# A change to a kernel

A Trainium2 kernel in raw Bass. Each change is traced through the code before it is run; then its result is given, and at the end why.

## The inputs

From the reference program:

~~~python
kernel_name = 'mk_flamingo_gated_d4_seqx_r8_6b99dd'
~~~

The reference program's inputs, by name, type and shape:

~~~text
x: float32 [8, 256, 128]
ctx_1024: float32 [8, 512, 128]
itok_BxS_8_8191: int32 [8, 256]
itok_BxS2_1_8191: int32 [8, 512]
mask_BxSxS2_if1: int32 [8, 256, 512]
mask_SxS2_bk0: bool [256, 512]
mask_BxS2_bk1: bool [8, 512]
g_xattn: float32 [4]
g_ffn: float32 [4]
L0_xattn_Wq: float32 [128, 128]
L0_xattn_bq: float32 [128]
L0_xattn_Wk: float32 [128, 128]
L0_xattn_bk: float32 [128]
L0_xattn_Wv: float32 [128, 128]
L0_xattn_bv: float32 [128]
L0_xattn_Wo: float32 [128, 128]
L0_xattn_bo: float32 [128]
L0_ffn_Wg: float32 [128, 8]
L0_ffn_W1: float32 [8, 128, 512]
L0_ffn_b1: float32 [8, 512]
L0_ffn_W2: float32 [8, 512, 128]
L0_ffn_b2: float32 [8, 128]
L1_xattn_w_query: float32 [128, 16, 64]
L1_xattn_b_query: float32 [16, 1, 64]
L1_xattn_w_value: float32 [128, 16, 64]
L1_xattn_b_value: float32 [16, 1, 64]
L1_xattn_w_key: float32 [128, 16, 64]
L1_xattn_b_key: float32 [16, 1, 64]
L1_xattn_w_projection: float32 [16, 128, 64]
L1_xattn_b_projection: float32 [1, 128]
L1_ffn_rhs: float32 [128, 128]
L2_xattn_W_q: float32 [128, 128]
L2_xattn_W_k: float32 [128, 128]
L2_xattn_W_v: float32 [128, 128]
L2_xattn_W_o: float32 [128, 128]
L2_ffn_router_W: float32 [128, 15]
L2_ffn_router_b: float32 [15]
L2_ffn_sW1: float32 [128, 128]
L2_ffn_sb1: float32 [128]
L2_ffn_sW2: float32 [128, 128]
L2_ffn_sb2: float32 [128]
L2_ffn_eW1: float32 [15, 128, 128]
L2_ffn_eb1: float32 [15, 128]
L2_ffn_eW2: float32 [15, 128, 128]
L2_ffn_eb2: float32 [15, 128]
L3_xattn_Wq: float32 [128, 128]
L3_xattn_bq: float32 [128]
L3_xattn_Wk: float32 [128, 128]
L3_xattn_bk: float32 [128]
L3_xattn_Wv: float32 [128, 128]
L3_xattn_bv: float32 [128]
L3_xattn_Wo: float32 [128, 128]
L3_xattn_bo: float32 [128]
L3_ffn_weight: float32 [128, 128]
L3_ffn_bias: float32 [128]
~~~

## The kernel

This version passes the check below. Parts that the changes do not touch are left out, as marked.

~~~python
from contextlib import ExitStack
import numpy as np
import concourse.bass as bass
from concourse import mybir
P = 128
B, S, S2, D = 8, 256, 512, 128
NTILE = B * S // P
QT = S // P
KT = S2 // P
CHUNK = 512
NCHUNK = B * S // CHUNK
HEADS = 16
# ... lines 13 to 22 left out
class Phase:
# ... lines 24 to 31 left out
    def sb(self, name, shape, dt=F32):
        return self.stack.enter_context(self.nc.sbuf_tensor(f"{self.name}_{name}", shape, dt))
    def ps(self, name, shape, dt=F32):
        return self.stack.enter_context(self.nc.psum_tensor(f"{self.name}_{name}", shape, dt))
    def sem(self, name):
        handle = self.nc.alloc_semaphore(f"{self.name}_{name}")
        Phase.used.append(handle)
        return handle
# ... lines 40 to 49 left out
def load_phase(nc, io, res):
    with Phase(nc, "load") as ph:
# ... lines 52 to 54 left out
        res.qkv_in, res.ctx_in = ph.sem("qkv_in"), [ph.sem(f"ctx_in{i}") for i in range(CTX_LOADS)]
        x_in = [ph.sem(f"x_in{c}") for c in range(NCHUNK)]
        stats_done, aggr_done, zeroed = ph.sem("stats_done"), ph.sem("aggr_done"), ph.sem("zeroed")
# ... lines 58 to 99 left out
def norm_phase(nc, io, res, name, transposed=True):
# ... lines 101 to 179 left out
def attend_layer0(nc, io, res, Q, K, V, O, scale):
# ... lines 181 to 185 left out
    rows = L0_GROUPS * L0_HEADS
# ... lines 187 to 403 left out
def project_out(nc, io, res, ph, O, wo_name, bo_name, gate):
# ... lines 405 to 410 left out
    stats_done, aggr_done, zeroed = ph.sem("stats_done"), ph.sem("aggr_done"), ph.sem("zeroed")
# ... lines 412 to 455 left out
def experts(nc, io, res, name, E, H, act_fn, weights, biases, out_bias, combine, router, beside):
# ... lines 457 to 459 left out
    with Phase(nc, name) as ph:
        router = router(ph)
        ahead = beside(ph)
# ... lines 463 to 586 left out
        self.io, self.res, self.E, self.top_k, self.w_name, self.b_name = io, res, E, top_k, w_name, b_name
# ... lines 588 to 594 left out
        self.w_in, self.logits, self.biased, self.topped, self.shifted, self.exped, self.summed, self.inverted, self.normed = (
            ph.sem(n) for n in ("router_in", "logits", "biased", "topped", "shifted", "exped", "summed", "inverted", "normed"))
# ... lines 597 to 604 left out
        res, b_name = self.res, self.b_name
# ... lines 606 to 667 left out
        row = outer.sb("row", [P, 2, NTILE], I32)
# ... lines 669 to 672 left out
def queue_up(nc, io, res, ph, val, idxf, onehot, xn_dram, weight, row, token):
# ... lines 674 to 684 left out
    first, pair, inv = ph.sb("first", [P, E]), ph.sb("pair", [P, NTILE]), ph.sb("inv", [P, NTILE])
# ... lines 686 to 691 left out
    const_in, xn_out = ph.sem("const_in"), ph.sem("xn_out")
# ... lines 693 to 790 left out
def queued_experts(nc, io, res, xn_dram, weight, row, token):
# ... lines 792 to 795 left out
    with Phase(nc, "f0e") as ph:
# ... lines 797 to 813 left out
        added, zeroed, stats_done, aggr_done = ph.sem("added"), ph.sem("zeroed"), ph.sem("stats_done"), ph.sem("aggr_done")
        with ph.block() as block:
            @block.sync
            def _(sp):
# ... lines 818 to 826 left out
                sp.wait_ge(zeroed, 2)
# ... lines 828 to 886 left out
            def _(dve):
# ... lines 888 to 892 left out
                for b in range(2):
                    dve.memset(b2[b][:], 0.0).then_inc(zeroed, 1)
# ... lines 895 to 902 left out
                for t in range(NTILE):
                    for k in range(2):
# ... lines 905 to 909 left out
                        dve.scalar_tensor_tensor(res.X[:, t, :], yg[:, t, k, :], weight[:, k, t:t + 1], res.X[:, t, :],
                                                 ALU.mult, ALU.add).then_inc(added, 1)
# ... lines 912 to 914 left out
class SharedRouter(Router):
    def __init__(self, ph, io, res, combine):
        super().__init__(ph, io, res, 15, 3, "L2_router_W", "L2_router_b")
        self.combine = combine
        self.mask = ph.sb("mask", [P, NTILE, 15])
        self.shared_done, self.step = ph.sem("shared_done"), ph.sem("route_step")
    def shared(self, dve):
        dve.tensor_copy(self.combine[:, 0, :], self.res.gates[:, 6:7].to_broadcast([P, NTILE])).then_inc(self.shared_done, 1)
        dve.wait_ge(self.shared_done, 1)
    def vector(self, dve):
        super().vector(dve)
        mask, onehot, step = self.mask, self.onehot, self.step
        dve.tensor_tensor(mask[:], onehot[:, 0], onehot[:, 1], ALU.add).then_inc(step, 1)
        dve.wait_ge(step, 1)
        dve.tensor_tensor(mask[:], mask[:], onehot[:, 2], ALU.add).then_inc(step, 1)
        dve.wait_ge(step, 2)
        dve.scalar_tensor_tensor(self.combine[:, 1:, :].rearrange("p e t -> p t e"), mask[:], self.res.gates[:, 6:7], self.prob[:],
# ... lines 932 to 938 left out
                router=lambda ph: SharedRouter(ph, io, res, combine),
                beside=lambda ph: MaskConstants(ph, res.narrow, io))
HEAD_E = D // HEADS
# ... lines 942 to 948 stand in the diff
SLOT = HEAD_E + 1
QUAD = 4
QUADS = HEADS // QUAD
HALF = HEADS // 2
class LayerTwo:
    name, weights, keys, q_bias = "a2", "L2", 0, False
    scale = 1.0 / float(np.sqrt(HEAD_E))
    gate, sink, slopes = 2, 1.0, True
class LayerThree:
# ... lines 958 to 971 stand in the diff
        self.pos_scr = nc.dram_tensor("pos_parts", [B, 3, S2], BF16).ap()
    def add_masks(self, ph):
        self.tri, self.triT = ph.sb("tri", [P, QT, S2], BF16), ph.sb("triT", [P, KT, S], BF16)
        self.padT, self.pad = ph.sb("padT", [P, B, KT]), ph.sb("pad", [P, B, S2], BF16)
class NarrowConstants:
# ... lines 977 to 987 stand in the diff
        sp.dma_start(self.pos[:], io["key_pos"]).then_inc(self.const_in, 16)
        sp.dma_start(self.slopes[:], io["c_slopes"]).then_inc(self.const_in, 16)
        for i, w in enumerate(("L2", "L3")):
            for tile, name in ((nb.wq, "_WqT"), (nb.wv, "_WvT"), (nb.wo, "_WoT")):
                sp.dma_start(tile[i][:], io[w + name]).then_inc(self.weights_in, 16)
        sp.dma_start(nb.bq[:], io["L3_bq"].unsqueeze(1)).then_inc(self.weights_in, 16)
        sp.dma_start(nb.bv[:], io["L3_bv"].unsqueeze(1)).then_inc(self.weights_in, 16)
        sp.dma_start(nb.bo[:], io["L3_bo"].unsqueeze(0)).then_inc(self.weights_in, 16)
# ... lines 996 to 1010 stand in the diff
        act.wait_ge(self.slopes_cut, 1)
    def vector(self, dve):
        p0, p1, p2 = (self.pos_parts[:, k, :] for k in range(3))
        cut = self.pos_cut
        dve.wait_ge(self.const_in, 32)
# ... lines 1016 to 1020 left out
        dve.wait_ge(cut, 3)
        dve.tensor_copy(p1, self.posr[:]).then_inc(cut, 1)
        dve.wait_ge(cut, 4)
# ... lines 1024 to 1034 stand in the diff
                pool.memset(heads, 1.0).then_inc(self.ones_set, 1)
        pool.wait_ge(self.ones_set, 2 * RING)
class MaskConstants:
    def __init__(self, ph, nb, io):
        self.nb, self.io = nb, io
        self.tri_i, self.triT_i = ph.sb("tri_i", [P, QT, S2], U8), ph.sb("triT_i", [P, KT, S], U8)
        self.padT_i, self.pad_i = ph.sb("padT_i", [P, B, KT], U8), ph.sb("pad_i", [P, B, S2], U8)
        self.mask_in, self.mask_done = ph.sem("mask_in"), ph.sem("mask_done")
    def gpsimd(self, pool):
        nb, io = self.nb, self.io
        pool.dma_start(self.tri_i[:], io["tri"].rearrange("(t p) k -> p t k", p=P)).then_inc(self.mask_in, 16)
        pool.dma_start(self.triT_i[:], io["triT"].rearrange("(t p) q -> p t q", p=P)).then_inc(self.mask_in, 16)
# ... lines 1047 to 1053 stand in the diff
        pool.tensor_scalar(nb.triT[:], self.triT_i[:], BIG, None, ALU.mult).then_inc(self.mask_done, 1)
        pool.tensor_copy(nb.padT[:], self.padT_i[:]).then_inc(self.mask_done, 1)
# ... lines 1056 to 1062 stand in the diff
        nb = res.narrow
        k_op, q_op, values, wq, wv, wo = nb.k_op, nb.q_op, nb.values, nb.wq[cfg.keys], nb.wv[cfg.keys], nb.wo[cfg.keys]
        bias_row, bqs = ph.sb("bias_row", [1, D]), ph.sb("bqs", [P, 1])
# ... lines 1066 to 1068 left out
        cT = [ph.sb(f"cT{i}", [P, S2]) for i in range(RING)]
        madd = [ph.sb(f"madd{i}", [P, QT, S2], BF16) for i in range(RING)]
        maddT = [ph.sb(f"maddT{i}", [P, KT, S], BF16) for i in range(RING)]
# ... lines 1072 to 1078 stand in the diff
        AT = ph.sb("AT", [P, S])
        junk = [ph.sb(f"junk{i}", [P, S2], BF16) for i in range(2)]
        carrier = [ph.sb(f"carrier{i}", [P, 1]) for i in range(2)]
        if cfg.slopes:
            mask_i = [ph.sb(f"mask{i}", [P, QT, S2], I32) for i in range(RING)]
            maskT_i = [ph.sb(f"maskT{i}", [P, KT, S], I32) for i in range(RING)]
        else:
# ... lines 1086 to 1101 stand in the diff
        v_made, v_out = ph.sem("v_made"), ph.sem("v_out")
        scored, exped, weighted = ph.sem("scored"), ph.sem("exped"), ph.sem("weighted")
        out_read, out_turned, den_done, rec_done, normed = (ph.sem(n) for n in ("out_read", "out_turned", "den_done", "rec_done", "normed"))
# ... lines 1105 to 1116 left out
        with ph.block() as block:
            @block.sync
            def _(sp):
                def load_masks(u, r):
                    if cfg.slopes:
                        one = bass.ds(u, 1)
                        sp.dma_start(mask_i[r][:], io["mask"][one].rearrange("o (t p) k -> p (o t) k", p=P)).then_inc(mask_in[r], 16)
                        sp.dma_start(maskT_i[r][:], io["maskT"][one].rearrange("o (t p) q -> p (o t) q", p=P)).then_inc(mask_in[r], 16)
                def load_keys(u, r):
# ... lines 1126 to 1145 stand in the diff
                    for b in range(2):
                        for part in range(3):
                            sp.dma_start(qs[2 * n + b, :, part].rearrange("j e t q -> j (e t) q"),
                                         y_parts[n][:, part, b * S:(b + 1) * S]).then_inc(stored[min(n, 1)], 16)
                def maxima(v, r, half):
                    sp.wait_ge(max_split, (2 * v + half + 1) * n_split)
# ... lines 1152 to 1159 stand in the diff
                store_queries(0)
                sp.wait_ge(stored[0], n_stores)
                load_queries(0, 0)
# ... lines 1163 to 1167 left out
                sp.wait_ge(stored[1], n_stores * (NCHUNK - 1))
                maxima(0, 0, 0)
                maxima(0, 0, 1)
                with sp.Fori(0, (B - 2) // RING) as i:
                    for k in range(RING):
                        v, r = RING * i + 2 + k, (2 + k) % RING
                        sp.wait_ge(exped, (v - 2) * HEADS + 1)
# ... lines 1175 to 1182 left out
            def _(pool):
                def masks(u, r, turn, first):
                    if cfg.slopes:
                        pool.wait_ge(mask_in[r], 32 * (turn + 1))
                    if not first:
                        pool.wait_ge(exped, (u - RING + 1) * HEADS)
                    if cfg.slopes:
                        pool.tensor_scalar(madd[r][:], mask_i[r][:], 0.0, -BIG, ALU.is_equal, ALU.mult).then_inc(masked, 1)
                        pool.tensor_scalar(maddT[r][:], maskT_i[r][:], 0.0, -BIG, ALU.is_equal, ALU.mult).then_inc(masked, 1)
                    else:
                        pool.tensor_copy(padT_now[r][:], padT[:, bass.ds(u, 1), :].rearrange("p o k -> p (o k)")).then_inc(pad_taken, 1)
                        pool.tensor_tensor(madd[r][:], tri[:], pad[:, bass.ds(u, 1), :].to_broadcast([P, QT, S2]), ALU.mult).then_inc(pad_mixed, 1)
                        pool.wait_ge(pad_mixed, u + 1)
                        pool.tensor_scalar(madd[r][:], madd[r][:], BIG, None, ALU.subtract).then_inc(masked, 1)
                        pool.wait_ge(pad_taken, u + 1)
                        for t in range(KT):
                            last = pool.tensor_scalar(maddT[r][:, t, :], triT[:, t, :], padT_now[r][:, t:t + 1], BIG, ALU.mult, ALU.subtract)
                        last.then_inc(masked, 1)
# ... lines 1201 to 1208 left out
            def _(pe):
                for n in range(NCHUNK):
                    if n >= 2:
                        pe.wait_ge(biased, n - 1)
                    pe.matmul(psM[n % 2][:], wq[:], res.xnT[:, n * CHUNK:(n + 1) * CHUNK], start=True, stop=True).then_inc(query_made, 1)
                if cfg.q_bias:
                    pe.matmul(psX[0:1, 0:D], nb.bv[:], wo[:], start=True, stop=True).then_inc(bias_made, 1)
# ... lines 1216 to 1228 left out
                def project(u):
                    pe.wait_ge(back_copied, u + 1)
                    for t in range(QT):
                        y = psX[:, t * P:(t + 1) * P]
                        if cfg.q_bias:
                            if t == 0:
                                pe.wait_ge(row_done, 1)
# ... lines 1236 to 1262 stand in the diff
                        if quad == 0 and not first:
                            pe.wait_ge(out_read, w)
# ... lines 1265 to 1271 stand in the diff
                        last.then_inc(weighted, 1)
                def step(v, r, turn, inner=False):
                    take_max, take_exp, finish = inner or v < B, inner or v >= 1, inner or v >= 2
                    before, first = (r - 1) % RING, not inner and v <= 1
                    if take_max:
                        pe.wait_ge(loaded[r], 16 * n_loads * (turn + 1))
                    if take_exp:
# ... lines 1279 to 1292 stand in the diff
                        if quad < 0 and finish:
                            weigh(v - 2, (r - 2) % RING, QUADS - 1, t, False)
                        if take_exp and s == MAX_SLOTS[1]:
                            turn_maxima(v - 1, before, 1)
# ... lines 1297 to 1304 left out
                        if take_max:
# ... lines 1306 to 1311 left out
                            if s == V_SLOT:
                                pe.wait_ge(max_split, 2 * n_split * v + n_split)
                                for t in range(KT):
# ... lines 1315 to 1317 left out
                for t in range(KT):
# ... lines 1319 to 1324 left out
            def _(act):
                if cfg.q_bias:
                    act.wait_ge(bias_scaled, 1)
                for n in range(NCHUNK):
# ... lines 1329 to 1331 left out
                    act.activation(y[n % 2][:], psM[n % 2][:], ACT.Identity, bias=bqs[:] if cfg.q_bias else 0.0, scale=cfg.scale).then_inc(biased, 1)
                def read_out(u):
                    act.wait_ge(weighted, (u + 1) * QUADS)
                    act.copy(OT[:], psO[:]).then_inc(out_read, 1)
                def copy_back(u):
                    act.wait_ge(back_turned, u + 1)
                    act.copy(AT[:], psX[:, 0:S]).then_inc(back_copied, 1)
                def copy_values(v, r):
                    act.wait_ge(v_made, v + 1)
                    for s in range(2):
                        act.copy(values[r][:].rearrange("p k (g s j) m -> p (k g) s j m", g=2, s=2)[:, :, s, :, s * SLOT:s * SLOT + HEAD_E],
                                 psX[:].rearrange("p (n s j c) -> p n s j c", s=2, j=4, c=HEAD_E)[:, :, s]).then_inc(v_out, 1)
                def step(v, r, turn, inner=False):
                    take_max, take_exp, finish = inner or v < B, inner or v >= 1, inner or v >= 2
                    for s in range(HEADS):
                        if take_exp:
                            n = (v - 1) * HEADS + s
# ... lines 1349 to 1355 stand in the diff
                            if s == BACK_SLOT:
                                copy_back(v - 2)
                        if take_max and s == V_SLOT:
# ... lines 1359 to 1363 left out
            def _(dve):
                if cfg.q_bias:
                    dve.tensor_scalar(bqs[:], nb.bq[:], cfg.scale, None, ALU.mult).then_inc(bias_scaled, 1)
# ... lines 1367 to 1376 left out
                if cfg.q_bias:
                    dve.wait_ge(bias_made, 1)
                    dve.tensor_tensor(bias_row[:], psX[0:1, 0:D], nb.bo[:], ALU.add).then_inc(row_done, 1)
                def normalise(u):
                    dve.wait_ge(out_turned, u + 1)
                    turned = psX[:].rearrange("p (n j m) -> p n j m", n=4, j=4)
                    dve.tensor_scalar(den[:], turned[:, :, :, HEAD_E:2 * SLOT:SLOT], cfg.sink, None, ALU.add).then_inc(den_done, 1)
# ... lines 1384 to 1386 left out
                    for s in range(2):
                        dve.tensor_tensor(A[:].rearrange("p t (g s j c) -> p (t g) s j c", g=2, s=2, j=4)[:, :, s],
                                          turned[:, :, :, s * SLOT:s * SLOT + HEAD_E],
                                          rec[:, :, :, s:s + 1].to_broadcast([P, 4, 4, HEAD_E]), ALU.mult).then_inc(normed, 1)
                def add(u):
# ... lines 1392 to 1403 stand in the diff
                    dve.wait_ge(max_turned, 2 * v + half + 1)
                    m, parts = psX[0:HALF * QT, 0:P], max_parts[half]
                    dve.tensor_scalar(parts[:, 0, :], m, -1.0, None, ALU.mult).then_inc(max_split, 1)
# ... lines 1407 to 1412 left out
                def step(v, r, turn, inner=False):
                    take_max, take_exp, finish = inner or v < B, inner or v >= 1, inner or v >= 2
                    if take_max:
                        dve.wait_ge(masked, 2 * v + 1)
                    for s in range(HEADS):
# ... lines 1418 to 1421 left out
                        if take_max:
                            maximum(v, r, s)
                        if take_exp and s == MAX_SLOTS[1]:
                            if inner or v >= 2:
                                dve.wait_ge(max_in[1], 96 * (v - 1))
                            split_max(v - 1, 1)
                        if finish:
                            if s == OUT_SLOT:
                                normalise(v - 2)
                            if s == PROJECT_SLOT:
                                add(v - 2)
                        if take_max and s == MAX_SLOTS[0]:
                            if inner or v >= 1:
                                dve.wait_ge(max_in[0], 96 * v)
# ... lines 1436 to 1438 left out
                add(B - 1)
# ... lines 1440 to 1443 left out
WIDE_V = HEADS * WIDE_E
W_PAIRS = HEADS // 2
VC = WIDE_V // CHUNK
def layer1_attention(nc, io, res):
    halves = 2
    with Phase(nc, "a1") as ph:
# ... lines 1450 to 1452 left out
        q_op = [ph.sb(f"q_op{i}", [P, HEADS, S]) for i in range(RING)]
        q_b = [ph.sb(f"q_b{i}", [P, S], BF16) for i in range(4)]
        values = [ph.sb(f"values{i}", [P, KT, WIDE_V]) for i in range(RING)]
        max_row = [ph.sb(f"max_row{i}", [P, HEADS * S], BF16) for i in range(RING)]
        mx = [ph.sb(f"mx{i}", [P, HEADS * QT]) for i in range(RING)]
        max_b = [ph.sb(f"max_b{i}", [HALF * QT, P], BF16) for i in range(2)]
        probs = [ph.sb(f"probs{i}", [P, KT, S]) for i in range(4)]
# ... lines 1460 to 1463 left out
        psM = [ph.ps(f"psM{i}", [P, S2]) for i in range(2)]
        psE = [ph.ps(f"psE{i}", [P, 2, S]) for i in range(halves)]
        psO = ph.ps("psO", [P, 2, S])
        psQ = [ph.ps(f"psQ{i}", [P, CHUNK]) for i in range(2)]
        psY = ph.ps("psY", [P, CHUNK])
        loaded = [ph.sem(f"loaded{i}") for i in range(RING)]
        cast, zeroed, q_cast = ph.sem("cast"), ph.sem("zeroed"), ph.sem("q_cast")
        q_made, q_out = ph.sem("q_made"), ph.sem("q_out")
        max_scored, max_read = ph.sem("max_scored"), ph.sem("max_read")
        max_turned, max_cast = ph.sem("max_turned"), ph.sem("max_cast")
        max_in = [ph.sem(f"max_in{i}") for i in range(2)]
        v_made, v_out = ph.sem("v_made"), ph.sem("v_out")
        scored, exped, weighted = ph.sem("scored"), ph.sem("exped"), ph.sem("weighted")
# ... lines 1477 to 1480 left out
        n_v = KT * VC
# ... lines 1482 to 1490 left out
        with ph.block() as block:
            @block.sync
            def _(sp):
                def load(u, r):
                    sp.dma_start(cT[r][:], io["ctxT"][:, bass.ds(u * S2, S2)]).then_inc(loaded[r], 16)
                def maxima(v, r, half):
                    sp.wait_ge(max_cast, 2 * v + half + 1)
                    sp.dma_start(max_row[r][0:1, half * HALF * S:(half + 1) * HALF * S].rearrange("o (n q) -> o n q", q=P), max_b[half][:]).then_inc(max_in[half], 16)
                load(0, 0)
                load(1, 1)
                sp.wait_ge(zeroed, RING)
# ... lines 1502 to 1513 left out
            def _(pool):
                for r in range(RING):
                    pool.memset(max_row[r][:], 0.0).then_inc(zeroed, 1)
                def heads(w, first):
                    for h in range(HEADS):
                        n = w * HEADS + h
                        pool.wait_ge(exped, (n + 1) * halves)
                        pool.tensor_tensor(half_sum[h % 2][:], probs[h % 4][:, 0:2, :], probs[h % 4][:, 2:4, :], ALU.add).then_inc(halved, 1)
# ... lines 1522 to 1524 left out
                        pool.tensor_tensor(key_sum[h % 4][:], half_sum[h % 2][:, 0, :], half_sum[h % 2][:, 1, :], ALU.add).then_inc(summed, 1)
                heads(0, True)
                with pool.Fori(1, B) as w:
                    heads(w, False)
            @block.tensor
            def _(pe):
# ... lines 1531 to 1534 left out
                def maximum(v, r, h, t, first):
                    n = QT * h + t
                    pe.wait_ge(q_cast, v * HEADS + h + 1)
                    if not (first and n < 2):
                        pe.wait_ge(max_read, v * HEADS * QT + n - 1)
                    pe.matmul(psM[t][:], q_b[h % 4][:, t * P:(t + 1) * P], cTb[r][:], start=True, stop=True).then_inc(max_scored, 1)
                def turn_maxima(v, r, half):
                    pe.wait_ge(max_read, (v * HEADS + (half + 1) * HALF) * QT)
                    pe.transpose(psY[0:HALF * QT, 0:P], mx[r][:, half * HALF * QT:(half + 1) * HALF * QT], res.ident[:]).then_inc(max_turned, 1)
                def score(w, r, h, half, first):
                    if h % HALF == 0 and half == 0:
                        pe.wait_ge(max_in[h // HALF], 16 * (w + 1))
                    if not (first and h == 0):
                        pe.wait_ge(exped, (w * HEADS + h - 1) * halves + half + 1)
                    for t in range(2):
                        k = (2 * half + t) * P
                        pe.matmul(psE[half][:, t, :], cT[r][:, k:k + P], q_op[r][:, h, :], start=(t == 0), stop=False, skip_group_check=True)
                    pe.matmul(psE[half][:], res.onesb[:], max_row[r][:, h * S:(h + 1) * S].unsqueeze(1).to_broadcast([P, 2, S]),
                              start=False, stop=True, skip_group_check=True).then_inc(scored, 1)
# ... lines 1554 to 1581 left out
                def step(v, r, turn, inner=False):
                    take_max, take_exp, finish = inner or v < B, inner or v >= 1, inner or v >= 2
                    first, before = not inner and v <= 1, (r - 1) % RING
# ... lines 1585 to 1634 left out
            def _(act):
# ... lines 1636 to 1641 left out
                def step(v, r, turn, inner=False):
                    take_max, take_exp = inner or v < B, inner or v >= 1
# ... lines 1644 to 1664 left out
            def _(dve):
# ... lines 1666 to 1670 left out
                def cast_maxima(v, half, again):
                    dve.wait_ge(max_turned, 2 * v + half + 1)
                    if again:
                        dve.wait_ge(max_in[half], 16 * v)
                    dve.tensor_scalar(max_b[half][:], psY[0:HALF * QT, 0:P], -1.0, None, ALU.mult).then_inc(max_cast, 1)
                def add(u):
                    dve.wait_ge(projected, u + 1)
                    x = res.X[:, bass.ds(u * QT, QT), :].rearrange("p t d -> p (t d)")
                    dve.scalar_tensor_tensor(x, psY[:, 0:S], res.gates[:, 1:2], x, ALU.mult, ALU.add).then_inc(added, 1)
                def step(v, r, turn, inner=False):
                    take_max, take_exp, finish = inner or v < B, inner or v >= 1, inner or v >= 2
                    first = not inner and v == 0
                    if take_max:
                        dve.wait_ge(loaded[r], 16 * (turn + 1))
                        dve.tensor_copy(cTb[r][:], cT[r][:]).then_inc(cast, 1)
                    for s in range(HEADS):
# ... lines 1687 to 1690 left out
                        if finish and s == OUT_SLOT:
                            add(v - 2)
                        if take_max:
                            for t in range(QT):
                                n = QT * s + t
                                dve.wait_ge(max_scored, v * HEADS * QT + n + 1)
                                dve.tensor_reduce(mx[r][:, n:n + 1], psM[t][:], AX.X, ALU.max).then_inc(max_read, 1)
                            if s == MAX_SLOTS[0]:
                                cast_maxima(v, 0, not first)
                        if take_exp and s == MAX_SLOTS[1]:
                            cast_maxima(v - 1, 1, inner or v >= 2)
                        if take_exp and s >= 3 and s % 2 == 1:
# ... lines 1703 to 1707 left out
                add(B - 1)
# ... lines 1709 to 1713 left out
def layer1_int8(nc, io, res):
    with Phase(nc, "q1") as ph:
        ahead = NarrowConstants(ph, res.narrow)
# ... lines 1717 to 1726 left out
        psW = ph.ps("psW", [P, CHUNK])
        psT = [ph.ps(f"psT{i}", [P, CHUNK]) for i in range(2)]
        psY = [ph.ps(f"psY{i}", [P, 4, D]) for i in range(2)]
# ... lines 1730 to 1732 left out
        with ph.block() as block:
            @block.sync
            def _(sp):
                sp.dma_start(wT[:], io["L1_rhsT"]).then_inc(w_in, 16)
                ahead.sync(sp, io)
            @block.gpsimd
            def _(pool):
                ahead.gpsimd(pool)
            @block.vector
            def _(dve):
# ... lines 1743 to 1754 left out
                dve.tensor_scalar(wr[:], wT[:], w_inv[:], ROUND, ALU.mult, ALU.add).then_inc(step, 1)
# ... lines 1756 to 1759 left out
                for c in range(NCHUNK):
                    four = xr[:, 4 * c:4 * c + 4, :]
                    for t in range(4 * c, 4 * c + 4):
                        dve.tensor_scalar(xr[:, t, :], res.xn[:, t, :], x_inv[:, t:t + 1], ROUND, ALU.mult, ALU.add).then_inc(x_step, 1)
# ... lines 1764 to 1771 left out
                ahead.vector(dve)
                dve.wait_ge(w_copied, 2)
                for c in range(NCHUNK):
# ... lines 1775 to 1779 left out
                    for k in range(4):
                        t = 4 * c + k
                        dve.wait_ge(scaled, t + 1)
                        dve.tensor_tensor(res.X[:, t, :], res.X[:, t, :], tmp[t % 4][:], ALU.add).then_inc(added, 1)
# ... lines 1784 to 1787 left out
            def _(pe):
# ... lines 1789 to 1800 left out
                for c in range(NCHUNK):
# ... lines 1802 to 1806 left out
                    for k in range(4):
                        t = 4 * c + k
                        last = pe.matmul(psY[c % 2][:, k, :], xq[:, t * P:(t + 1) * P], wq[:], start=True, stop=True)
# ... lines 1810 to 1816 stand in the diff
                ahead.scalar(act)
def layer3_ternary(nc, io, res):
    with Phase(nc, "q3") as ph:
# ... lines 1820 to 1830 left out
        psS = ph.ps("psS", [P, CHUNK])
        psT = [ph.ps(f"psT{i}", [P, CHUNK]) for i in range(2)]
        psY = [ph.ps(f"psY{i}", [P, 4, D]) for i in range(2)]
# ... lines 1834 to 1837 left out
        with ph.block() as block:
# ... lines 1839 to 1843 left out
            def _(dve):
                dve.tensor_reduce(x_abs[:], res.xn[:], AX.XY, ALU.max, apply_absolute_value=True).then_inc(x_reduced, 1)
                dve.wait_ge(w_in, 32)
                dve.tensor_reduce(w_abs[:], w[:], AX.X, ALU.add, apply_absolute_value=True).then_inc(w_reduced, 1)
# ... lines 1848 to 1862 left out
                dve.tensor_scalar(xr[:], res.xn[:], x_inv[:], ROUND, ALU.mult, ALU.add).then_inc(step, 1)
# ... lines 1864 to 1867 left out
                for c in range(NCHUNK):
                    dve.wait_ge(made, c + 1)
                    for k in range(4):
                        t = 4 * c + k
                        dve.scalar_tensor_tensor(tmp[k % 2][:], psY[c % 2][:, k, :], out_scale[:], bias[:],
                                                 ALU.mult, ALU.add).then_inc(scaled, 1)
                        dve.wait_ge(scaled, t + 1)
                        dve.tensor_tensor(res.X[:, t, :], res.X[:, t, :], tmp[k % 2][:], ALU.add).then_inc(added, 1)
# ... lines 1876 to 1901 left out
            def _(act):
                for c in range(NCHUNK):
                    act.wait_ge(turned, c + 1)
                    act.copy(xq[:, c * CHUNK:(c + 1) * CHUNK], psT[c % 2][:]).then_inc(copied, 1)
def more_layouts(a, io):
# ... lines 1907 to 1920 left out
    io["mask"] = a["mask_BxSxS2_if1"]
# ... lines 1922 to 1925 left out
    io["padT"] = np.ascontiguousarray(a["mask_BxS2_bk1"].reshape(B, KT, P).transpose(2, 0, 1))
    ratio = 2.0 ** (-8.0 / HEADS)
    rest = np.array([ratio ** i for i in range(1, HEADS + 1)], np.float32)
    io["c_slopes"] = np.zeros((9, HEADS, S), np.float32)
# ... lines 1930 to 1933 left out
    io["c_slopes"] = io["c_slopes"].reshape(9, PAIRS, 2, S).transpose(0, 2, 1, 3).reshape(9, HEADS, S)
# ... lines 1935 to 1941 left out
def build(nc, io):
    res = Resident()
    with Phase(nc, "res") as ph:
        res.X = ph.sb("X", [P, NTILE, D])
        res.xn = ph.sb("xn", [P, NTILE, D])
        res.xnT = ph.sb("xnT", [P, NTILE * P])
        res.stats, res.mv = ph.sb("stats", [P, NTILE, 6]), ph.sb("mv", [P, NTILE, 2])
        res.gates = ph.sb("gates", [P, 8])
        res.ident = ph.sb("ident", [P, P])
        res.identb = ph.sb("identb", [P, P], BF16)
        res.ones = ph.sb("ones", [P, P])
        res.onesb = ph.sb("onesb", [P, P], BF16)
        with Phase(nc, "ahead") as pa:
# ... lines 1955 to 1959 left out
            res.keys = [nc.dram_tensor(f"keys{i}", [B, 2, 3, HEAD_E, PAIRS, S2], BF16).ap() for i in (2, 3)]
# ... lines 1961 to 2021 left out
~~~

## The check

Each version is built for the chip and then run in the instruction-level simulator with its race detector on. The run must end, and the outputs must be finite and agree with the reference within bounds. A version can fail by a data race, a semaphore race, a deadlock, NaN or inf, wrong values, a read of memory that it has not written, or a refusal by the build. The simulator fills memory that was never written with NaN and refuses most reads of bytes that still belong to an earlier tile. The race detector takes semaphore waits and drains, with what follows from them, as order. Queue order serves between TensorE's matmuls and transposes, except in the row-tile case below; on another engine it does not order a compute instruction's write after an earlier compute instruction's read, whatever the distance. It also counts as data races, when nothing orders them, two engines on one PSUM bank and 32-partition quadrant, reads included; two matmuls from different row tiles of one tiling mode into one bank and quadrant; and two Pool instructions in which different Q7 cores both read or both write the same 16 partitions, the cores being counted from each operand's start partition. A wait on an engine's compute instruction covers its earlier compute instructions. Most reads of SBUF or PSUM bytes last written under another tensor's name are refused, padding included.

## Change 1, to the kernel above

~~~diff
--- before.py
+++ after.py
@@ -942,7 +942,7 @@
 PAIRS = HEADS // 2
 COMBOS = ((0, 0), (0, 1), (0, 2), (1, 0), (1, 1), (2, 0))
 HEAD_ROWS = len(COMBOS) * HEAD_E
-COMBO_ROWS = 2 * HEAD_ROWS
+GROUP_ROWS = 64
 RUNS = ((0, 3), (3, 5), (5, 6))
 RING = 3
 V_COLS = 32
@@ -958,14 +958,12 @@
     name, weights, keys, q_bias = "a3", "L3", 1, True
     scale = float(D) ** -0.5
     gate, sink, slopes = 3, 0.0, False
-def op_place(h):
-    return h % 2 * PAIRS + h // 2
 def max_place(h, t):
     return (h // HALF * HALF + h % 2 * (HALF // 2) + h % HALF // 2) * QT + t
 class NarrowBuffers:
     def __init__(self, nc, ph):
         self.k_op = [ph.sb(f"k_op{i}", [P, PAIRS, S2], BF16) for i in range(RING)]
-        self.q_op = [ph.sb(f"q_op{i}", [P, HEADS, S], BF16) for i in range(RING)]
+        self.q_op = [ph.sb(f"q_op{i}", [P, PAIRS, S], BF16) for i in range(RING)]
         self.values = [ph.sb(f"values{i}", [P, KT, HEADS, V_COLS]) for i in range(RING)]
         self.wq, self.wv, self.wo = ([ph.sb(f"{n}{i}", [P, D]) for i in range(2)] for n in ("wq", "wv", "wo"))
         self.bq, self.bv, self.bo = ph.sb("bq", [P, 1]), ph.sb("bv", [P, 1]), ph.sb("bo", [1, D])
@@ -977,11 +975,10 @@
     def __init__(self, ph, nb):
         self.nb = nb
         self.slopes, self.slopes_b = ph.sb("slopes", [9, HEADS, S]), ph.sb("slopes_b", [9, HEADS, S], BF16)
-        self.zeros = ph.sb("zeros", [P, S], BF16)
         self.pos = ph.sb("pos", [B, S2], I32)
         self.posf, self.posr = ph.sb("posf", [B, S2]), ph.sb("posr", [B, S2])
         self.pos_parts = ph.sb("pos_parts", [B, 3, S2], BF16)
-        self.const_in, self.zeroed, self.filled, self.ones_set = (ph.sem(n) for n in ("const_in", "zeroed", "filled", "ones_set"))
+        self.const_in, self.filled, self.ones_set = (ph.sem(n) for n in ("const_in", "filled", "ones_set"))
         self.slopes_cut, self.pos_cut, self.placed, self.weights_in = (ph.sem(n) for n in ("slopes_cut", "pos_cut", "placed", "weights_in"))
     def sync(self, sp, io):
         nb = self.nb
@@ -996,15 +993,12 @@
         sp.wait_ge(self.pos_cut, 5)
         sp.dma_start(nb.pos_scr, self.pos_parts[:]).then_inc(self.placed, 16)
         sp.wait_ge(self.slopes_cut, 1)
-        sp.wait_ge(self.zeroed, RING)
         for r in range(RING):
-            sp.dma_start(nb.q_op[r][COMBO_ROWS:COMBO_ROWS + 9], self.slopes_b[:]).then_inc(self.placed, 16)
-        sp.wait_ge(self.placed, 16 * (RING + 1))
+            for j in range(2):
+                at = j * GROUP_ROWS + HEAD_ROWS
+                sp.dma_start(nb.q_op[r][at:at + 9], self.slopes_b[:, j * PAIRS:(j + 1) * PAIRS, :]).then_inc(self.placed, 16)
+        sp.wait_ge(self.placed, 16 * (2 * RING + 1))
         sp.wait_ge(self.weights_in, 16 * 9)
-    def scalar_zeros(self, act):
-        act.wait_ge(self.filled, 1)
-        for r in range(RING):
-            act.copy(self.nb.q_op[r][:], self.zeros[:].unsqueeze(1).to_broadcast([P, HEADS, S])).then_inc(self.zeroed, 1)
     def scalar(self, act):
         act.wait_ge(self.const_in, 32)
         act.copy(self.slopes_b[:], self.slopes[:]).then_inc(self.slopes_cut, 1)
@@ -1024,11 +1018,10 @@
         dve.tensor_tensor(p2, self.posr[:], p1, ALU.subtract).then_inc(cut, 1)
     def gpsimd(self, pool):
         nb = self.nb
-        pool.memset(self.zeros[:], 0.0).then_inc(self.filled, 1)
         for r in range(RING):
             pool.memset(nb.values[r][:], 0.0).then_inc(self.filled, 1)
             pool.memset(nb.k_op[r][:], 1.0).then_inc(self.filled, 1)
-        pool.wait_ge(self.filled, 2 * RING + 1)
+        pool.wait_ge(self.filled, 2 * RING)
         for r in range(RING):
             for s in range(2):
                 heads = nb.values[r][:].rearrange("p k (g s j) m -> p (k g) s j m", g=2, s=2)[:, :, s, :, s * SLOT + HEAD_E]
@@ -1047,7 +1040,7 @@
         pool.dma_start(self.padT_i[:], io["padT"]).then_inc(self.mask_in, 16)
         pool.dma_start(self.pad_i[:].rearrange("p b k -> p (b k)"), io["pad"].partition_broadcast(P)).then_inc(self.mask_in, 16)
         for r in range(RING):
-            pool.memset(nb.k_op[r][COMBO_ROWS:P], 1.0).then_inc(self.mask_done, 1)
+            pool.memset(nb.k_op[r][:], 1.0).then_inc(self.mask_done, 1)
         pool.wait_ge(self.mask_done, RING)
         pool.wait_ge(self.mask_in, 64)
         pool.tensor_scalar(nb.tri[:], self.tri_i[:], BIG, None, ALU.mult).then_inc(self.mask_done, 1)
@@ -1056,7 +1049,7 @@
         pool.tensor_copy(nb.pad[:], self.pad_i[:]).then_inc(self.mask_done, 1)
         pool.wait_ge(self.mask_done, RING + 4)
 def narrow_attention(nc, io, res, cfg):
-    rows = COMBO_ROWS + (9 if cfg.slopes else 0)
+    rows = HEAD_ROWS + (9 if cfg.slopes else 0)
     with Phase(nc, cfg.name) as ph:
         qs = nc.dram_tensor(cfg.name + "_qs", [B, 2, 3, HEAD_E, PAIRS, S], BF16).ap()
         ks = res.keys[cfg.keys]
@@ -1072,7 +1065,7 @@
         mx = [ph.sb(f"mx{i}", [P, HEADS * QT]) for i in range(RING)]
         max_rest = ph.sb("max_rest", [HALF * QT, P])
         max_parts = [ph.sb(f"max_parts{i}", [HALF * QT, 3, P], BF16) for i in range(2)]
-        probs = [ph.sb(f"probs{i}", [P, KT, S]) for i in range(2 * QUAD)]
+        probs = ph.sb("probs", [P, 2 * QUAD, KT, S])
         OT = ph.sb("OT", [P, 2, S])
         den, rec = ph.sb("den", [P, 4, 4, 2]), ph.sb("rec", [P, 4, 4, 2])
         A = ph.sb("A", [P, QT, D])
@@ -1086,16 +1079,16 @@
             tri, triT, padT, pad = nb.tri, nb.triT, nb.padT, nb.pad
             padT_now = [ph.sb(f"padT_now{i}", [P, KT]) for i in range(RING)]
         psM = [ph.ps(f"psM{i}", [P, S2]) for i in range(2)]
-        psE = [ph.ps(f"psE{i}", [P, KT, S]) for i in range(2)]
+        psE = [ph.ps(f"psE{i}", [P, 2, 2, S]) for i in range(2)]
         psO = ph.ps("psO", [P, 2, S])
         psX = ph.ps("psX", [P, CHUNK])
         stats_done, aggr_done = ph.sem("stats_done"), ph.sem("aggr_done")
-        n_loads, n_stores = 4 * len(RUNS) + 1 + 3 * cfg.slopes, 2 * 3 * 16
+        n_loads, n_stores = 4 * len(RUNS) + 1 + 6 * cfg.slopes, 2 * 3 * 16
         biased, split, stored = ph.sem("biased"), ph.sem("split"), [ph.sem(f"stored{i}") for i in range(2)]
         query_made, bias_scaled, bias_made, row_done = (ph.sem(n) for n in ("query_made", "bias_scaled", "bias_made", "row_done"))
         mask_in = [ph.sem(f"mask_in{i}") for i in range(RING)]
         loaded = [ph.sem(f"loaded{i}") for i in range(RING)]
-        masked = ph.sem("masked")
+        masked, half_masked = ph.sem("masked"), ph.sem("half_masked")
         max_scored, max_read = ph.sem("max_scored"), ph.sem("max_read")
         max_turned, max_split = ph.sem("max_turned"), ph.sem("max_split")
         max_in = [ph.sem(f"max_in{i}") for i in range(2)]
@@ -1126,20 +1119,20 @@
                     one = bass.ds(u, 1)
                     for j in range(2):
                         for first, end in RUNS:
-                            rows_j = slice(j * HEAD_ROWS + first * HEAD_E, j * HEAD_ROWS + end * HEAD_E)
+                            rows_j = slice(j * GROUP_ROWS + first * HEAD_E, j * GROUP_ROWS + end * HEAD_E)
                             sp.dma_start(k_op[r][rows_j].rearrange("p t k -> p (t k)"),
                                          ks[one, j, 0:end - first].rearrange("o c e t k -> (o c e) (t k)")).then_inc(loaded[r], 16)
                     if cfg.slopes:
-                        for a in range(3):
-                            at = COMBO_ROWS + 3 * a
+                        for j, a in ((j, a) for j in range(2) for a in range(3)):
+                            at = j * GROUP_ROWS + HEAD_ROWS + 3 * a
                             sp.dma_start(k_op[r][at:at + 3], nb.pos_scr[one].rearrange("o c k -> (o c) k").unsqueeze(1).to_broadcast([3, PAIRS, S2])).then_inc(loaded[r], 16)
                     sp.dma_start(cT[r][:], io["ctxT"][:, bass.ds(u * S2, S2)]).then_inc(loaded[r], 16)
                 def load_queries(u, r):
                     one = bass.ds(u, 1)
                     for j in range(2):
                         for part, (first, end) in enumerate(RUNS):
-                            rows_j = slice(j * HEAD_ROWS + first * HEAD_E, j * HEAD_ROWS + end * HEAD_E)
-                            sp.dma_start(q_op[r][rows_j, j * PAIRS:(j + 1) * PAIRS, :].rearrange("p t q -> p (t q)"),
+                            rows_j = slice(j * GROUP_ROWS + first * HEAD_E, j * GROUP_ROWS + end * HEAD_E)
+                            sp.dma_start(q_op[r][rows_j].rearrange("p t q -> p (t q)"),
                                          qs[one, j, part].rearrange("o e t q -> o e (t q)").to_broadcast([end - first, HEAD_E, PAIRS * S])).then_inc(loaded[r], 16)
                 def store_queries(n):
                     sp.wait_ge(split, 4 * n + 4)
@@ -1152,8 +1145,8 @@
                     n = HALF // 2
                     for c in range(3):
                         for j in range(2):
-                            heads = slice(j * PAIRS + half * n, j * PAIRS + (half + 1) * n)
-                            sp.dma_start(q_op[r][rows + c:rows + c + 1, heads, :].rearrange("o h (t q) -> o (h t) q", q=P),
+                            at = j * GROUP_ROWS + rows + c
+                            sp.dma_start(q_op[r][at:at + 1, half * n:(half + 1) * n, :].rearrange("o h (t q) -> o (h t) q", q=P),
                                          max_parts[half][j * n * QT:(j + 1) * n * QT, c, :]).then_inc(max_in[half], 16)
                 load_masks(0, 0)
                 load_keys(0, 0)
@@ -1236,27 +1229,31 @@
                             pe.matmul(y, res.ones[0:1, :], bias_row[:], start=True, stop=False)
                         last = pe.matmul(y, AT[:, t * P:(t + 1) * P], wo[:], start=not cfg.q_bias, stop=True)
                     last.then_inc(projected, 1)
-                def maximum(v, r, h, t, first):
-                    n = QT * h + t
+                def maximum(v, r, s, j, first):
+                    n = QT * s + j
                     if not (first and n < 2):
                         pe.wait_ge(max_read, v * HEADS * QT + n - 1)
-                    pe.matmul(psM[t][:], q_op[r][0:rows, op_place(h), t * P:(t + 1) * P], k_op[r][0:rows, h // 2, :],
+                    group = slice(j * GROUP_ROWS, j * GROUP_ROWS + rows)
+                    pe.matmul(psM[j][:], q_op[r][group, s // 2, s % 2 * P:(s % 2 + 1) * P], k_op[r][group, s // 2, :],
                               start=True, stop=True).then_inc(max_scored, 1)
                 def turn_maxima(v, r, half):
                     pe.wait_ge(max_read, (v * HEADS + (half + 1) * HALF) * QT)
                     pe.transpose(psX[0:HALF * QT, 0:P], mx[r][:, half * HALF * QT:(half + 1) * HALF * QT], res.ident[:]).then_inc(max_turned, 1)
-                def score(w, r, h, ts, first):
-                    if ts[0] == 0:
-                        if h % HALF == 0:
-                            pe.wait_ge(max_in[h // HALF], 96 * (w + 1))
-                        if not (first and h < 2):
-                            pe.wait_ge(exped, w * HEADS + h - 1)
-                    for t in ts:
-                        out = psE[h % 2][:, t, :]
-                        pe.matmul(out, k_op[r][0:rows + 3, h // 2, t * P:(t + 1) * P], q_op[r][0:rows + 3, op_place(h), :], start=True, stop=False)
-                        last = pe.matmul(out, res.identb[:], maddT[r][:, t, :], start=False, stop=True)
-                    if ts[-1] == KT - 1:
-                        last.then_inc(scored, 1)
+                def score(w, r, s, first):
+                    if s % HALF == 0:
+                        pe.wait_ge(max_in[s // HALF], 96 * (w + 1))
+                    if not (first and s < 2):
+                        pe.wait_ge(exped, w * HEADS + s - 1)
+                    for k in range(2):
+                        at = (s % 2 * 2 + k) * P
+                        for j in range(2):
+                            group = slice(j * GROUP_ROWS, j * GROUP_ROWS + rows + 3)
+                            pe.matmul(psE[s % 2][:, j, k, :], k_op[r][group, s // 2, at:at + P], q_op[r][group, s // 2, :],
+                                      start=(k == 0), stop=False, skip_group_check=True)
+                def mask(r, s, j, row_group, last):
+                    group = slice(row_group * GROUP_ROWS, (row_group + 1) * GROUP_ROWS)
+                    return pe.matmul(psE[s % 2][:, j, :, :], res.identb[group, :], maddT[r][group, s % 2 * 2:s % 2 * 2 + 2, :],
+                                     start=False, stop=last, skip_group_check=True)
                 def weigh(w, r, quad, t, first):
                     if t == 0:
                         pe.wait_ge(exped, w * HEADS + (quad + 1) * QUAD)
@@ -1265,7 +1262,7 @@
                     g, s = quad // 2, quad % 2
                     for j in range(QUAD):
                         h = quad * QUAD + j
-                        last = pe.matmul(psO[32 * j:32 * j + 32, g, :], values[r][:, t, h, :], probs[h % (2 * QUAD)][:, t, :],
+                        last = pe.matmul(psO[32 * j:32 * j + 32, g, :], values[r][:, t, h, :], probs[:, h % (2 * QUAD), t, :],
                                          start=(s == 0 and t == 0), stop=(s == 1 and t == KT - 1),
                                          tile_position=(0, 32 * j), skip_group_check=True)
                     if t == KT - 1:
@@ -1279,14 +1276,17 @@
                         pe.wait_ge(masked, v * 2)
                         pe.wait_ge(v_out, 2 * v)
                     for s in range(HEADS):
+                        if take_exp:
+                            score(v - 1, before, s, first)
+                            mask(before, s, 0, 0, False)
+                            mask(before, s, 1, 1, False).then_inc(half_masked, 1)
                         if take_max:
-                            maximum(v, r, s, 0, first and v == 0)
+                            for j in range(2):
+                                maximum(v, r, s, j, first and v == 0)
                         if take_exp:
-                            score(v - 1, before, s, (0, 1), first)
-                        if take_max:
-                            maximum(v, r, s, 1, first and v == 0)
-                        if take_exp:
-                            score(v - 1, before, s, (2, 3), first)
+                            pe.wait_ge(half_masked, (v - 1) * HEADS + s + 1)
+                            mask(before, s, 1, 0, True)
+                            mask(before, s, 0, 1, True).then_inc(scored, 1)
                         quad, t = s // QUAD - 1, s % QUAD
                         if quad >= 0 and take_exp:
                             weigh(v - 1, before, quad, t, first)
@@ -1349,7 +1349,8 @@
                             act.wait_ge(scored, n + 1)
                             if not (not inner and v == 1 and s < 2 * QUAD):
                                 act.wait_ge(weighted, (v - 1) * QUADS + s // QUAD - 1)
-                            act.activation(probs[s % (2 * QUAD)][:], psE[s % 2][:], ACT.Exp).then_inc(exped, 1)
+                            head, k = s // 2 * 2 % (2 * QUAD), s % 2 * 2
+                            act.activation(probs[:, head:head + 2, k:k + 2, :], psE[s % 2][:], ACT.Exp).then_inc(exped, 1)
                         if finish:
                             if s == READ_SLOT:
                                 read_out(v - 2)
@@ -1392,12 +1393,13 @@
                     dve.wait_ge(projected, u + 1)
                     x = res.X[:, bass.ds(u * QT, QT), :].rearrange("p t d -> p (t d)")
                     dve.scalar_tensor_tensor(x, psX[:, 0:S], res.gates[:, cfg.gate:cfg.gate + 1], x, ALU.mult, ALU.add).then_inc(added, 1)
-                def maximum(v, r, h):
-                    for t in range(QT):
-                        n = QT * h + t
-                        dve.wait_ge(max_scored, v * HEADS * QT + n + 1)
-                        dve.memset(carrier[t][:], 0.0)
-                        dve.tensor_tensor_reduce(junk[t][:], psM[t][:], madd[r][:, t, :], 1.0, -3.0e38, ALU.add, ALU.max,
+                def maximum(v, r, s):
+                    t = s % 2
+                    for j in range(2):
+                        h = s // 2 * 2 + j
+                        dve.wait_ge(max_scored, v * HEADS * QT + QT * s + j + 1)
+                        dve.memset(carrier[j][:], 0.0)
+                        dve.tensor_tensor_reduce(junk[j][:], psM[j][:], madd[r][:, t, :], 1.0, -3.0e38, ALU.add, ALU.max,
                                                  mx[r][:, max_place(h, t):max_place(h, t) + 1]).then_inc(max_read, 1)
                 def split_max(v, half):
                     done = (2 * v + half) * n_split
@@ -1810,7 +1812,6 @@
                     last.then_inc(made, 1)
             @block.scalar
             def _(act):
-                ahead.scalar_zeros(act)
                 for c in range(NCHUNK):
                     act.wait_ge(turned, c + 1)
                     act.copy(xq[:, c * CHUNK:(c + 1) * CHUNK], psT[c % 2][:]).then_inc(copied, 1)
~~~

### Trace

1. Hunks in order.
 - Constants: `COMBO_ROWS` (96) goes and `GROUP_ROWS = 64` comes; `op_place` goes.
 - `q_op` shrinks to `[P, PAIRS, S]`.
 - `zeros`, the semaphore `zeroed` and `scalar_zeros` go, with their waits and the call in `layer1_int8`. `filled` is now waited at 6.
 - The slopes DMAs become two per slot, with `placed` waited at 16*7.
 - `MaskConstants` sets all of `k_op` to 1.0.
 - `rows` becomes 48 + 9 or 48.
 - `probs` becomes one tensor, and `psE` becomes `[P, 2, 2, S]`.
 - `n_loads` becomes 13 + 6 for slopes. `half_masked` is new.
 - Key, position, query and maxima DMAs use rows from 0 and 64.
 - PE `maximum` and `score` change, `mask` is new, and the step order changes. ACT's exp and DVE's `maximum` take new indices.

2. Row layout. HEAD_E = 8, so HEAD_ROWS = 48. With slopes, group 0 holds rows 0..47 combos, 48..56 slopes/positions and 57..59 maxima; group 1 has the same at +64, ending at 123. Score reads 60 rows, and 60 <= 64. Without slopes it is 48 + 3 = 51. Each K is over 32 and starts at 0 or 64, which are legal row starts, and both operands start on the same partition.

3. Who writes those bytes? `k_op`: `pool.memset(nb.k_op[r][:], 1.0)` fills all 128 partitions. `load_keys` then overwrites 0..47 and 64..111, and the position DMAs 48..56 and 112..120. Rows 57..59 and 121..123 stay 1.0, as the maxima rows need. In a3 the maxima rows are 48..50, which hold positions after a2. The new full memset in `MaskConstants` restores 1.0 there, and a3's loads touch only rows 0..47 of each group. The old form, from row 96, would not have done it.

4. Does the missing zero fill leave `q_op` unwritten bytes that are read? Maximum reads 57 rows: 48 by `load_queries`, 9 by the slopes DMAs. Score adds 3 rows written by `maxima` and waited by `max_in` at 96*(w+1), that is 3 parts * 2 groups * 16. Rows 60..63 and 124..127 enter no operand. In a3, maximum reads 48 rows and score 51, the last three rewritten by `maxima`. Head selection, once done by zeros in the other group's rows, is now done by the row slice. Closed.

5. Counts. `placed`: one store plus 6 slope DMAs = 7, wait 112. `filled`: 3 values + 3 `k_op` = 6, and its only other printed waiter, `scalar_zeros`, is gone. `loaded`: 6 keys + 6 positions + 1 cT + 6 queries = 19 = 12 + 1 + 6; a3 gives 13. `c_slopes` is laid out parity-major by its transpose, so `slopes_b[:, j * PAIRS:(j + 1) * PAIRS, :]` is parity j. All agree.

6. Maxima order. `max_place(h, t)` for h = 3, t = 1 is (0 + 4 + 1)*2 + 1 = 11. `max_parts` rows for j = 1 are 8..15, pair 1, t 1 = 11. The destination is group 1, pairs half*4.., so pair 1. PE's s = 3, j = 1 is pair 1, query tile 1, and DVE takes h = 3//2*2 + 1 = 3, t = 1. For s = 15, j = 1: h = 15, t = 1, column (8 + 4 + 3)*2 + 1 = 31. Half 0 is complete after s = 7, with `max_read` at v*32 + 16, which is the wait in `turn_maxima`.

7. `psM`. n = 2s + j and PE waits `max_read` >= v*32 + n - 1, so the read of n - 2, the same bank, is done. At v = 1, s = 0, j = 0 the wait is 31, covering index 30, the last use of psM[0]. Bank j is written only by row group j, so no two row tiles meet there. Earlier query projections use 128 rows, another mode. The lines between that loop and the first maximum are left out; the first write of psM[0] stands where it stood in dependency terms.

8. `psE` size: 2*2*256*4 = 4096 bytes, two banks, j choosing the bank. Total 4 + 2 + 1 + 1 = 8 banks. Do row tiles collide? Score k, j writes bank j from row tile j. `mask(before, s, 0, 0)` and `mask(before, s, 1, 1)` keep tile = bank. Then `mask(.., 1, 0, True)` puts tile 0 in bank 1 and `mask(.., 0, 1, True)` tile 1 in bank 0. Before them stands `pe.wait_ge(half_masked, (v - 1) * HEADS + s + 1)`. The increment sits on mask(1,1), the last of the first six matmuls, and matmuls complete in program order by the Trainium skill's TensorE page, so the wait covers the writes of both tiles.

9. Does the wait value hold? Step v = 1, s = 0: needs 1, given by its own increment. v = 4, s = 7: 3*16 + 8 = 56, and 56 increments have been issued. v = 8, s = 15: 7*16 + 16 = 128. The increment always precedes its wait on the same queue, so it cannot block itself.

10. Next use of the pair: score s + 2 waits `exped` >= w*16 + s + 1, so the exp of s is done. That exp waited on `scored`, which sits on mask(0,1), the last of all writes to both banks. Row tile 1's write to bank 0 is thus ordered before tile 0's next one. At w > 0, s = 0: exped >= 16w - 1, the exp of s = 14 of w - 1, same buffer. Closed.

11. Written bits. k = 0 has start=True and clears its whole bank; k = 1, start=False, finds bits clear in columns 256..511 and overwrites; the masks then add over all 512 columns. Group 0's k = 0 precedes group 0's k = 1, and bank 1 is independent, so the PSUM page's rule for two groups in a bank is met.

12. Is the mask complete? `identb[0:64, :]` with `maddT[0:64]` adds keys 0..63 to output partitions 0..63 and zero elsewhere; row group 1 does 64..127. Bank 0 gets groups 0 and 1, bank 1 gets 1 and 0. Tile slice s%2*2..+2 matches score's `at`. BIG is finite, so 0*BIG adds 0. N = 512 fits a bank.

13. Exp. s = 5: head = 4, k = 2, and psE j, k go to heads 4, 5, key tiles 2, 3. Weigh of quad 1 waits exped >= w*16 + 8, after s = 7, when heads 4..7 have all four tiles. Slot reuse: s = 8 writes slots 0, 1, last used by quad 0, and waits weighted >= (v - 1)*4 + 1. Heads of s lie in quad s//4, so the unchanged wait holds. At v = 2, s = 0: weighted >= 3, quad 2 of the previous context, slots 0..3. Right. `probs` keeps 8 * 4096 bytes in all.

14. Deadlock from moving score before maximum? At s = 8 score waits `max_in[1]`, which needs DVE to pass slot MAX_SLOTS[1]; that DVE slot needs maxima up to the same slot and `turn_maxima` for that half, which PE issues in the same slot. The constant is left out. The old order held score 8 behind the same wait, with only half of maximum 8 before it. A DVE slot needs both its maxima, so slot 8 could not have been reached then, and the constant must be below 8. At s = 0 the wait concerns the previous step's first half. No cycle.

15. Ring reuse: SP waits `exped` >= (v - 2)*16 + 1, past all scores of v - 3; `maddT` reuse waits exped (u - 2)*16, again past the last mask of that slot. The maxima DMAs write rows 57..59, outside the maximum matmuls' rows.

16. Weighing. No fault found. The riskiest new access is row tile 0 writing bank 1 and tile 1 writing bank 0, closed by the `half_masked` wait and, for the next round, by `exped`. The remaining doubt is in omitted lines that might still name `COMBO_ROWS` or `op_place`. The forecast is a pass.

Verdict before the run: it passes the check (chance of passing: 85 in 100).

### Result

The version passed the check. It also gave the right result on a Trainium2 chip.

## Why change 1 passed

A near version failed with a data race:

~~~text
PsumBankConflict: PSUM bank conflict (core 0): PE WRITE(a2_psE0) and the earlier PE WRITE(a2_psE0) both use PSUM bank 3, partitions 0-31, and nothing orders them: the earlier instruction is PE instruction #2628 and engine PE is only synchronized with PE instructions through #2622. PSUM collision: two Tensor Engine matmuls from different row tiles (stationary operands at SBUF partitions 64 and 0, tiling mode 64x128) write the same PSUM bank quadrant (partitions 0-127 and 0-127) without ordering. The PE array runs different row tiles of one tiling mode concurrently; on trn2 this is NRT error 1004 (PSUM_COLLISION) at 4 or more fp32 columns per matmul and silently wrong sums at 1-2 columns.
[cut]
~~~

From that version to this one:

~~~diff
--- before.py
+++ after.py
@@ -1089,5 +1089,5 @@
         mask_in = [ph.sem(f"mask_in{i}") for i in range(RING)]
         loaded = [ph.sem(f"loaded{i}") for i in range(RING)]
-        masked = ph.sem("masked")
+        masked, half_masked = ph.sem("masked"), ph.sem("half_masked")
         max_scored, max_read = ph.sem("max_scored"), ph.sem("max_read")
         max_turned, max_split = ph.sem("max_turned"), ph.sem("max_split")
@@ -1280,9 +1280,10 @@
                             score(v - 1, before, s, first)
                             mask(before, s, 0, 0, False)
-                            mask(before, s, 1, 1, False)
+                            mask(before, s, 1, 1, False).then_inc(half_masked, 1)
                         if take_max:
                             for j in range(2):
                                 maximum(v, r, s, j, first and v == 0)
                         if take_exp:
+                            pe.wait_ge(half_masked, (v - 1) * HEADS + s + 1)
                             mask(before, s, 1, 0, True)
                             mask(before, s, 0, 1, True).then_inc(scored, 1)
~~~

The easiest place to break is `psE`, where each context slot adds the mask in 64-row halves. `mask(before, s, 1, 0, True)` sends row tile 0 into the `j = 1` bank, which `score` and `mask(before, s, 1, 1, False)` had just written from row tile 64. `mask(before, s, 0, 1, True)` does the reverse in the other bank. By the PSUM page and the message, queue order does not order different row tiles of one tiling mode that write one bank and quadrant.

The near version had the same matmuls without `half_masked`. Its message names `a2_psE0`, bank 3, stationary operands at partitions 64 and 0. With the printed allocation order, `psE0` likely holds banks 2 and 3, so the pair is likely `mask(.., 1, 1, ..)` or an earlier row-64 write of that bank, against `mask(.., 1, 0, ..)`.

Here `mask(before, s, 1, 1, False).then_inc(half_masked, 1)` marks the last of the six first matmuls, and `pe.wait_ge(half_masked, (v - 1) * HEADS + s + 1)` holds both crossed masks until it completes. The next use of the pair is held by `pe.wait_ge(exped, w * HEADS + s - 1)`, since that exp had waited on `scored`, set by the last crossed mask. The maxima matmuls need no such wait among themselves: of them, only those of row group `j` write `psM[j]`.

The trace in hindsight. The forecast was right. Steps 8 to 10 decided it: the crossed row tiles, the wait on `half_masked` with values 1, 56 and 128, and the `exped` wait before reuse. Step 14 had to infer that `MAX_SLOTS[1]` is below 8, as the constant is left out; the inference holds, since `turn_maxima` for that half follows `score` in its slot. Step 7 left the handover of `psM` from the query projections partly to omitted lines. The pass settles both for the simulator, together with step 16's doubt about leftover uses of the removed names; the correct chip result is a separate run that agrees.

To carry over. When matmuls of one tiling mode are split over row groups and a later one writes a PSUM bank and quadrant that another row group has just written, look between the two on the TensorE queue for a semaphore wait that covers the earlier matmul, or an explicit drain, and likewise for one that covers the later matmul before the bank's next use by the first row group.
